# A change to a kernel

A Trainium2 kernel in Tile for eight cores. Each change is traced through the code before it is run; then its result is given, and at the end why.

## The inputs

From the reference program:

~~~python
kernel_name = 'mk_cond_seq_d2_seqx_r2_52c14e'
~~~

The reference program's inputs, by name, type and shape, before any split over the cores:

~~~text
x: bfloat16 [8, 512, 512]
cond_1024: bfloat16 [8, 512]
L0_cond_g1: bfloat16 [512]
L0_cond_w_ada1: bfloat16 [1024, 512]
L0_cond_b_ada1: bfloat16 [1024]
L0_cond_w_qkv: bfloat16 [1536, 512]
L0_cond_b_qkv: bfloat16 [1536]
L0_cond_w_proj: bfloat16 [512, 512]
L0_cond_b_proj: bfloat16 [512]
L0_cond_g2: bfloat16 [512]
L0_cond_w_ada2: bfloat16 [1024, 512]
L0_cond_b_ada2: bfloat16 [1024]
L0_cond_w_fc1: bfloat16 [2048, 512]
L0_cond_b_fc1: bfloat16 [2048]
L0_cond_w_fc2: bfloat16 [512, 2048]
L0_cond_b_fc2: bfloat16 [512]
L1_cond_norm1_w: bfloat16 [512]
L1_cond_film1_w: bfloat16 [512, 1024]
L1_cond_film1_b: bfloat16 [1024]
L1_cond_q_w: bfloat16 [512, 512]
L1_cond_q_b: bfloat16 [512]
L1_cond_k_w: bfloat16 [512, 512]
L1_cond_k_b: bfloat16 [512]
L1_cond_v_w: bfloat16 [512, 512]
L1_cond_v_b: bfloat16 [512]
L1_cond_proj_w: bfloat16 [512, 512]
L1_cond_proj_b: bfloat16 [512]
L1_cond_norm2_w: bfloat16 [512]
L1_cond_film2_w: bfloat16 [512, 1024]
L1_cond_film2_b: bfloat16 [1024]
L1_cond_mlp_w1: bfloat16 [512, 2048]
L1_cond_mlp_b1: bfloat16 [2048]
L1_cond_mlp_w2: bfloat16 [2048, 512]
L1_cond_mlp_b2: bfloat16 [512]
~~~

## The kernel

This version passes the check below. Parts that the changes do not touch are left out, as marked.

~~~python
from contextlib import ExitStack
from concourse import mybir
import concourse.bass as bass
AF = mybir.ActivationFunctionType
ALU = mybir.AluOpType
AX = mybir.AxisListType
BF = mybir.dt.bfloat16
F16 = mybir.dt.float16
F32 = mybir.dt.float32
I16 = mybir.dt.int16
ALL8 = ("core_a", "core_b", "hbm")
AB = ("core_a", "core_b")
GROUPS = [list(range(8))]
def input_shard_spec():
    return {
        "x": (ALL8, None, None),
        "L0_cond_w_ada1": (ALL8, None),
        "L0_cond_b_ada1": (ALL8,),
        "L0_cond_w_ada2": (ALL8, None),
        "L0_cond_b_ada2": (ALL8,),
        "L0_cond_w_qkv": ("hbm", AB),
        "L0_cond_w_proj": ("hbm", AB),
# ... lines 23 to 34 left out
def kernel(tc, ins, outs):
    nc = tc.nc
    out = outs[0]
    V, S, G, T = nc.vector, nc.scalar, nc.gpsimd, nc.tensor
    ET = mybir.EngineType
    L0 = lambda n: ins["L0_cond_" + n]
    L1 = lambda n: ins["L1_cond_" + n]
    with ExitStack() as es:
        es.enter_context(tc.manual_schedule())
        cp = es.enter_context(tc.sbuf_pool(name="cp", bufs=1))
        wp = es.enter_context(tc.sbuf_pool(name="wp", bufs=1))
        rp = es.enter_context(tc.sbuf_pool(name="rp", bufs=1))
        sp = es.enter_context(tc.sbuf_pool(name="sp", bufs=8))
        wk_ = es.enter_context(tc.sbuf_pool(name="wk", bufs=2))
# ... lines 49 to 56 left out
        def gps(dt=F32, n=512):
            return gp.tile([128, n], dt, name="g", tag="g")
        def load(eng, pool, shape, nm, ap):
            t = pool.tile(shape, BF, name=nm)
            eng.dma_start(out=t[:], in_=ap)
            return t
# ... lines 63 to 70 left out
        def brow(nm, ap):
            return load(nc.sync, cp, [128, 512], nm, ap.partition_broadcast(128))
        def after(dma, inst):
            tc.add_manual_dep(dma.ins, inst.ins.name,
                              mybir.DependencyInfo(mybir.DependencyClass.Sync, mybir.DependencyReason.DATA),
                              reason="keep bulk loads behind a small exchange")
        idb = cp.tile([128, 128], BF, name="idb")
        idf = cp.tile([128, 128], F32, name="idf")
        idh = cp.tile([128, 128], F16, name="idh")
        onf = cp.tile([128, 128], F32, name="onf")
        onbb = cp.tile([128, 128], BF, name="onbb")
# ... lines 82 to 89 left out
        cnt = cp.tile([1, 6], F32, name="cnt")
        for i, n in enumerate((1024 * 512, 1536 * 512, 1024 * 512, 512 * 512, 2048 * 512, 2048 * 512)):
            V.memset(cnt[:, i:i + 1], 1.0 / n)
        mhalf = cp.tile([128, 4], F32, name="mhalf")
        V.memset(mhalf[:], -0.5)
        m1536 = cp.tile([128, 1], F32, name="m1536")
        V.memset(m1536[:], -1536.0)
        p1536 = cp.tile([128, 1], F32, name="p1536")
        V.memset(p1536[:], 1536.0)
        selz = cp.tile([128, 4, 32], BF, name="selz")
# ... lines 100 to 102 left out
        bmask = cp.tile([128, 4, 16], BF, name="bmask")
# ... lines 104 to 107 left out
        def rstd_of(ss, n):
            ms = sp.tile([128, 4], F32, name="ms", tag="ms")
            G.tensor_scalar(out=ms[:, :n], in0=ss, scalar1=1e-6, scalar2=None, op0=ALU.add)
            rs = sp.tile([128, 4], F32, name="rstd", tag="rstd")
            G.tensor_tensor(out=rs[:, :n], in0=ms[:, :n], in1=mhalf[:, :n], op=ALU.pow)
            return rs
        def transpose4(src, dst, eng, pool=None):
            ps = (pool or gps)(BF)
            for k in range(4):
                T.transpose(ps[:, 128 * k:128 * k + 128], src[:, 128 * k:128 * k + 128], idb[:])
            v = ps[:].rearrange("p (k c) -> p k c", c=128)
            if eng is S:
                S.activation(dst, v, AF.Copy)
            else:
                V.tensor_copy(dst, v)
        x1a = cp.tile([1, 8, 2], F32, name="x1a")
        x1b = cp.tile([1, 8, 4], F32, name="x1b")
        e1r = st.tile([1, 8, 128], BF, name="e1r")
        e2r = cp.tile([1, 8, 640], BF, name="e2r")
        w1_ = wp.tile([128, 8192], BF, name="w1", tag="w1")
        qkvT = w1_[:, 0:6144].rearrange("p (r f) -> p r f", r=8)
        projT = w1_[:, 6144:8192].rearrange("p (r f) -> p r f", r=8)
        fc1T = wp.tile([128, 8, 1024], BF, name="fc1T", tag="w2")
        fc2T = wp.tile([128, 8, 1024], BF, name="fc2T", tag="w3")
        aw = wp.tile([128, 8, 520], BF, name="aw")
        xdT = rp.tile([128, 4, 512], BF, name="xdT", tag="b")
        turn = [0]
        def sps(dt=F32, n=512):
            turn[0] += 1
            pool, tag = ((ap_, "sc"), (op_, "po"), (ap_, "sc"), (op_, "pz"))[turn[0] % 4]
            return pool.tile([128, n], dt, name="sps", tag=tag)
# ... lines 139 to 144 left out
        with ss_:
            def share(dst, src, i, acq, **kw):
                kw = kw or dict(repeat="R p f -> S p R f")
                inc = cc.remote_dma_broadcast_einops(dst, src, remote_sem=cc.sems[i], **kw)
                cc.wait_inc(cc.sems[i], inc, acquire=[acq])
            junk = st.tile([128, 1024], BF, name="junk")
            acc = st.tile([128, 2], F32, name="acc")
            accb = st.tile([128, 4], F32, name="accb")
            def sums(a, c0, n, dst, i):
                ps = sps()
                T.matmul(ps[0:1, 0:n], onf[:, 0:1], a[:, 0:n], start=True, stop=True)
                x = st.tile([1, 4], F32, name="x1s%d" % i)
                r = V.tensor_tensor(out=x[:, 0:n], in0=ps[0:1, 0:n], in1=cnt[:, c0:c0 + n], op=ALU.mult)
                share(dst[:], x[:, 0:n], i, dst[:])
                return r
            V.tensor_reduce(out=acc[:, 0:1], in_=wa1[:], axis=AX.X, op=ALU.add, apply_absolute_value=True)
            S.activation(junk[:, 0:768], wqkv[:], AF.Abs, accum_out=acc[:, 1:2])
            cm = st.tile([8, 4], F32, name="cm")
# ... lines 163 to 166 left out
            xt = rp.tile([128, 4, 512], BF, name="xt")
            for t in range(0, 4, 2):
                d = nc.sync.dma_start(out=xt[:, t:t + 2],
                                      in_=ins["x"][0].rearrange("(p t) f -> p t f", t=4)[:, t:t + 2])
                if t == 0:
                    after(d, sent_a)
            wq = load(nc.sync, st, [128, 512], "wq", L1("q_w")[:, :])
            wv = load(nc.sync, st, [128, 512], "wv", L1("v_w")[:, :])
            g1b = brow("g1b", L0("g1")[:])
            wk = load(nc.sync, st, [128, 2, 512], "wk", L1("k_w")[:, :].rearrange("(t p) d -> p t d", p=128))
            stg = cp.tile([56, 128], BF, name="stg")
            rows = {}
# ... lines 179 to 183 left out
            ):
                nc.sync.dma_start(out=stg[r0:r0 + n, :], in_=src.rearrange("(r c) -> r c", c=128))
                rows[nm] = r0
                r0 += n
            bb = {}
            for nm, ap in (("ba2", L0("b_ada2")), ("fb1", L1("film1_b")), ("fb2", L1("film2_b"))):
                bb[nm] = load(nc.sync, s2, [8, 128], nm, ap[:].partition_broadcast(8))
            pbh = load(nc.sync, s2, [8, 256], "pbh", L1("proj_b")[:].partition_broadcast(8))
            cqh = st.tile([8, 512], F16, name="cqh")
            cq = st.tile([8, 512], BF, name="cq")
            V.tensor_scalar(out=cqh[:], in0=cc_[:], scalar1=cm[:, 2:3], scalar2=1536.0, op0=ALU.mult, op1=ALU.add)
            V.tensor_scalar(out=cq[:], in0=cqh[:], scalar1=1536.0, scalar2=cm[:, 1:2], op0=ALU.subtract, op1=ALU.mult)
            cT = s2.tile([128, 2, 4, 8], BF, name="cT")
            ps = sps(BF)
# ... lines 198 to 206 left out
            def scales(xr, n, nm):
                ps = sps()
                T.matmul(ps[:, 0:8 * n], onf[0:1, :], xr[:].rearrange("p r f -> p (r f)"), start=True, stop=True)
                isw = cp.tile([128, n], F32, name="isw" + nm)
                sw = cp.tile([128, n], F32, name="sw" + nm)
                V.tensor_reduce(out=isw[:], in_=ps[:, 0:8 * n].rearrange("p (r f) -> p f r", r=8), axis=AX.X,
                                op=ALU.add)
                V.tensor_scalar(out=isw[:], in0=isw[:], scalar1=1e-5, scalar2=None, op0=ALU.max)
                V.reciprocal(sw[:], isw[:])
                return isw, sw
            def tern(w, sc, n, nm, pool=st):
                y = pool.tile([128, n], F16, name="y" + nm)
                V.tensor_scalar(out=y[:], in0=w[:], scalar1=sc, scalar2=1536.0, op0=ALU.mult, op1=ALU.add)
                V.tensor_scalar(out=y[:], in0=y[:], scalar1=1537.0, scalar2=1535.0, op0=ALU.min, op1=ALU.max)
                return y
            def tpost(y, nb):
                ps = sps(F16, 1024)
                for j in range(nb):
                    T.transpose(ps[:, 128 * j:128 * j + 128], y[:, 128 * j:128 * j + 128], idh[:])
                return ps
            def tpevac(ps, nb, dst, eng):
                v = ps[:, 0:128 * nb].rearrange("p (j c) -> p j c", c=128)
                if eng is V:
                    V.tensor_scalar(out=dst, in0=v, scalar1=1536.0, scalar2=None, op0=ALU.subtract)
                else:
                    S.activation(dst, v, AF.Identity, bias=m1536[:, 0:1])
            ssx = st.tile([128, 4], F32, name="ssx")
            for t in range(4):
                S.activation(junk[:, 0:512], xt[:, t], AF.Square, scale=512 ** -0.5, accum_out=ssx[:, t:t + 1])
            rx = rstd_of(ssx[:], 4)
            xn = rp.tile([128, 4, 512], BF, name="xn", tag="a")
            for t in (3, 0, 1, 2):
                S.activation(xn[:, t], xt[:, t], AF.Copy, scale=rx[:, t:t + 1])
            iswa, swa = scales(x1a, 2, "a")
            a1T = st.tile([128, 4, 128], BF, name="a1T")
            pa = tpost(tern(wa1, swa[:, 0:1], 512, "a1"), 4)
            yq = tern(wqkv, swa[:, 1:2], 768, "qkv")
            tpevac(pa, 4, a1T[:], V)
            ps = sps()
            for k in range(4):
                T.matmul(ps[0:8, 0:128], cT[:, 0, k], a1T[:, k], start=(k == 0), stop=(k == 3))
            e1 = st.tile([8, 128], BF, name="e1")
            sent_e1 = V.scalar_tensor_tensor(out=e1[:], in0=ps[0:8, 0:128], scalar=iswa[0:8, 0:1], in1=ba1[:],
                                             op0=ALU.mult, op1=ALU.add)
            share(e1r[:], e1[:], 2, e1r[:], rearrange="R (S p) f -> S p R f")
            qkvS = st.tile([128, 768], BF, name="qkvS")
            tpevac(tpost(yq, 6), 6, qkvS[:].rearrange("p (c j) -> p j c", j=6), V)
            share(qkvT, qkvS[:], 3, w1_[:, 0:6144])
            wpj = s2.tile([128, 4, 256], BF, name="wpj")
            d = nc.sync.dma_start(out=wpj[:], in_=L1("proj_w")[:, :].rearrange("(k p) o -> p k o", p=128))
            after(d, sent_e1)
            fl1 = load(nc.sync, s2, [128, 4, 128], "fl1", L1("film1_w")[:, :].rearrange("(k p) o -> p k o", p=128))
            fl2 = load(nc.sync, s2, [128, 4, 128], "fl2", L1("film2_w")[:, :].rearrange("(k p) o -> p k o", p=128))
            g2b = brow("g2b", L0("g2")[:])
            bvb = brow("bvb", L0("b_qkv")[1024:1536])
            bpb = brow("bpb", L0("b_proj")[:])
            bf2b = brow("bf2b", L0("b_fc2")[:])
            mb2b = brow("mb2b", L1("mlp_b2")[:])
            def tpb(srcs, nm):
                ps = sps(BF, 1024)
                for j, s in enumerate(srcs):
                    T.transpose(ps[:, 128 * j:128 * j + 128], s, idb[:])
                r = s2.tile([128, 128 * len(srcs)], BF, name=nm)
                S.activation(r[:], ps[:, 0:128 * len(srcs)], AF.Copy)
                return r
            blk = lambda w, k: w[:, 128 * k:128 * k + 128]
            wqT = tpb([blk(wq, k) for k in range(4)], "wqT")
            wvT = tpb([blk(wv, k) for k in range(4)], "wvT")
            iswb, swb = scales(x1b, 4, "b")
            projS = st.tile([128, 256], BF, name="projS")
            ypr = tern(wpr, swb[:, 1:2], 256, "pr")
            ppr = tpost(ypr, 2)
            ya2 = tern(wa2, swb[:, 0:1], 512, "a2")
            def modrows(er, gb, nm, pool, eng):
                ps = pool()
                T.matmul(ps[:], onb[0:1, :], er[:, 0:4, 0:128], start=True, stop=True)
                a = cp.tile([128, 512], BF, name="modA" + nm)
# ... lines 284 to 286 left out
                b = cp.tile([128, 512], BF, name="modB" + nm)
                if eng is S:
                    S.activation(b[:], ps[:], AF.Copy)
                else:
                    V.tensor_copy(b[:], ps[:])
                return a, b
            yf1 = tern(wf1, swb[:, 2:3], 1024, "f1")
            ps = sps(BF)
            T.transpose(ps[:, 0:56], stg[:], idb[0:56, 0:56])
            vec = cp.tile([128, 56], F32, name="vec")
            vqb = cp.tile([128, 8], BF, name="vqb")
            V.tensor_copy(vec[:], ps[:, 0:56])
            V.tensor_copy(vqb[:], ps[:, 48:56])
            vrep = s2.tile([128, 4, 8], BF, name="vrep")
            V.tensor_copy(vrep[:], vqb[:, 4:8].unsqueeze(2).to_broadcast([128, 4, 8]))
            A1, B1 = modrows(e1r, g1b, "1", gps, S)
            tpevac(ppr, 2, projS[:].rearrange("p (c j) -> p j c", j=2), S)
            share(projT, projS[:], 4, w1_[:, 6144:8192])
            fc1S = rp.tile([128, 1024], BF, name="fc1S", tag="f0")
            tpevac(tpost(yf1, 8), 8, fc1S[:].rearrange("p (c j) -> p j c", j=8), S)
            share(fc1T[:], fc1S[:], 6, fc1T[:])
            pa2 = tpost(ya2, 4)
            a2T = s2.tile([128, 4, 128], BF, name="a2T")
            tpevac(pa2, 4, a2T[:], S)
            wkT = tpb([wk[:, t, 128 * k:128 * k + 128] for k in range(4) for t in range(2)], "wkT")
            pe2 = ap_.tile([128, 1024], F32, name="pe2", tag="sc")
            paw = ap_.tile([128, 1024], F32, name="paw", tag="sc")
            for k in range(4):
                T.matmul(paw[:, 512:768], blk(wvT, k), wpj[:, k], start=(k == 0), stop=(k == 3))
            for k in range(4):
                T.matmul(pe2[0:8, 512:768], vrep[:, k], wpj[:, k], start=(k == 0), stop=(k == 3))
# ... lines 318 to 322 left out
            for k in range(4):
                T.matmul(paw[:, 0:256], blk(wqT, k), wkT[:, 256 * k:256 * k + 256], start=(k == 0), stop=(k == 3))
            for t in range(2):
                for k in range(4):
                    T.matmul(paw[:, 256 + t:257 + t], wkT[:, 256 * k + 128 * t:256 * k + 128 * t + 128], vqb[:, k:k + 1],
                             start=(k == 0), stop=(k == 3))
            xm = [wk_.tile([128, 512], BF, name="xm", tag="xm", bufs=4) for _ in range(4)]
            mq = [sp.tile([128, 3, 2], F32, name="mq", tag="mq") for _ in range(2)]
            ym = [None] * 4
            def mul_a(t, E=V):
                E.tensor_tensor(out=xm[t][:], in0=xn[:, t], in1=A1[:], op=ALU.mult)
            def add_b(t, E=V):
                E.tensor_tensor(out=xm[t][:], in0=xm[t][:], in1=B1[:], op=ALU.add)
            def amax(t):
                V.tensor_reduce(out=mq[t // 2][:, 0, t % 2:t % 2 + 1], in_=xm[t][:], axis=AX.X, op=ALU.max,
                                apply_absolute_value=True)
            def step(p):
                V.tensor_scalar(out=mq[p][:, 1], in0=mq[p][:, 0], scalar1=1e-5, scalar2=1.0 / 127, op0=ALU.max,
                                op1=ALU.mult)
            def inv(p):
                V.reciprocal(mq[p][:, 2], mq[p][:, 1])
                for t in (2 * p, 2 * p + 1):
                    ym[t] = wk_.tile([128, 512], F16, name="qy", tag="qy", bufs=3)
                    S.activation(ym[t][:], xm[t][:], AF.Identity, scale=mq[p][:, 2, t % 2:t % 2 + 1], bias=p1536[:, 0:1])
            xqs = [None] * 4
            def finq(t):
                xq = xqs[t] = wk_.tile([128, 512], BF, name="xq", tag="xq", bufs=3)
                V.tensor_scalar(out=xq[:], in0=ym[t][:], scalar1=1536.0, scalar2=mq[t // 2][:, 1, t % 2:t % 2 + 1],
                                op0=ALU.subtract, op1=ALU.mult)
            def fint(t, eng):
                transpose4(xqs[t][:], xdT[:, :, 128 * t:128 * t + 128], eng)
            mul_a(3, G)
# ... lines 355 to 370 left out
            finq(1)
            fint(0, V)
            finq(2)
            fint(1, V)
            finq(3)
            fint(2, S)
            WQ = qkvT.rearrange("p (k h) c -> p k (h c)", h=2)
            WP = projT.rearrange("p (k h) c -> p k (h c)", h=2)
            qT = rp.tile([128, 4, 512], BF, name="qT", tag="c")
            kT = rp.tile([128, 4, 512], BF, name="kT", tag="d")
            vv = rp.tile([128, 4, 512], BF, name="vv", tag="e")
            isa = lambda i: iswa[:, i:i + 1]
            isb = lambda i: iswb[:, i:i + 1]
            def proj_q(g, hf):
                tk = slice(256 * hf, 256 * hf + 256)
                ps = gps(n=256)
                for k in range(4):
                    T.matmul(ps[:], WQ[:, k, 128 * g:128 * g + 128], xdT[:, k, tk], start=(k == 0), stop=(k == 3))
                V.tensor_scalar(out=qT[:, g, tk], in0=ps[:], scalar1=isa(1), scalar2=col("bqk", g), op0=ALU.mult,
                                op1=ALU.add)
            def proj_k(g):
                ps = gps()
                for k in range(4):
                    T.matmul(ps[:], WQ[:, k, 512 + 128 * g:640 + 128 * g], xdT[:, k], start=(k == 0), stop=(k == 3))
                    if k == 1:
                        yield
                V.tensor_scalar(out=kT[:, g], in0=ps[:], scalar1=isa(1), scalar2=col("bqk", 4 + g), op0=ALU.mult,
                                op1=ALU.add)
            def proj_v(t, ps):
                for k in range(4):
                    T.matmul(ps[:], xdT[:, k, 128 * t:128 * t + 128], WQ[:, k, 1024:1536], start=(k == 0),
                             stop=(k == 3))
            def evac_v(t, ps):
                V.scalar_tensor_tensor(out=vv[:, t], in0=ps[:], scalar=isa(1), in1=bvb[:], op0=ALU.mult, op1=ALU.add)
            col = lambda nm, i: vec[:, rows[nm] + i:rows[nm] + i + 1]
            vps = [op_.tile([128, 512], F32, name="vps", tag=tg) for tg in ("po", "pz")]
            e2 = s2.tile([8, 640], BF, name="e2")
            aws = s2.tile([128, 520], BF, name="aws")
            V.memset(aws[:, 258:264], 0.0)
            proj_q(0, 0)
            V.tensor_tensor(out=e2[:, 128:256], in0=pe2[0:8, 128:256], in1=bb["fb1"][:], op=ALU.add)
            proj_v(0, vps[0])
            V.tensor_tensor(out=e2[:, 256:384], in0=pe2[0:8, 256:384], in1=bb["fb2"][:], op=ALU.add)
            V.tensor_tensor(out=e2[:, 384:640], in0=pe2[0:8, 512:768], in1=pbh[:], op=ALU.add)
            fint(3, S)
            V.scalar_tensor_tensor(out=e2[:, 0:128], in0=pe2[0:8, 0:128], scalar=iswb[0:8, 0:1], in1=bb["ba2"][:],
                                   op0=ALU.mult, op1=ALU.add)
            share(e2r[:], e2[:], 5, e2r[:], rearrange="R (S p) f -> S p R f")
            proj_v(1, vps[1])
            evac_v(0, vps[0])
            V.tensor_copy(aws[:, 0:258], paw[:, 0:258])
            for _ in proj_k(0):
                pass
            S.activation(aws[:, 264:520], paw[:, 512:768], AF.Copy)
            evac_v(1, vps[1])
            share(aw[:], aws[:], 7, aw[:])
        def values2():
            for t in (2, 3):
                ps = gps()
                proj_v(t, ps)
                evac_v(t, ps)
        yf2 = s2.tile([128, 1024], F16, name="yf2")
        G.tensor_scalar(out=yf2[:], in0=wf2[:], scalar1=swb[:, 3:4], scalar2=1536.0, op0=ALU.mult, op1=ALU.add)
        G.tensor_scalar(out=yf2[:], in0=yf2[:], scalar1=1535.0, scalar2=1537.0, op0=ALU.max, op1=ALU.min)
        def share_fc2():
            fc2S = s2.tile([128, 2, 512], BF, name="fc2S")
            ps = gps(F16, 1024)
            for j in range(8):
                T.transpose(ps[:, 128 * j:128 * j + 128], yf2[:, 128 * j:128 * j + 128], idh[:])
            tpevac(ps, 8, fc2S[:].rearrange("p k (c j) -> p j k c", j=4), S)
            share(fc2T[:], fc2S[:].rearrange("p k f -> p (k f)"), 8, fc2T[:])
        e2b = cp.tile([128, 8, 128], BF, name="e2b")
        bvp = cp.tile([128, 512], BF, name="bvp")
        A2 = cp.tile([128, 512], BF, name="modA2")
        B2 = e2b[:, 4:8].rearrange("p r c -> p (r c)")
        ucol = cp.tile([128, 4], F32, name="ucol")
        fcol = [cp.tile([128, 8], F32, name="fcol%d" % i) for i in range(2)]
        e2d = nc.dram_tensor("e2d", [8, 640], BF, kind="Internal").ap()
        nc.sync.dma_start(out=e2d[:, :], in_=e2r[0:1].rearrange("o r c -> (o r) c"))
        nc.sync.dma_start(out=e2b[:], in_=e2d[:, 0:128].partition_broadcast(128))
        nc.sync.dma_start(out=bvp[:].rearrange("p (r c) -> p r c", r=2), in_=e2d[0:2, 384:640].partition_broadcast(128))
        def second_rows():
            ps = gps()
# ... lines 454 to 464 left out
            V.scalar_tensor_tensor(out=A2[:], in0=e2b[:, 0:4].rearrange("p r c -> p (r c)"), scalar=1.0, in1=g2b[:],
                                   op0=ALU.add, op1=ALU.mult)
            V.tensor_copy(ucol[:].rearrange("p (h t) -> p h t", h=2), aw[:, 0:2, 256:258])
        late = {}
        def keep_warm(n):
            ps = gps()
            for _ in range(n):
                T.matmul(ps[:], idb[:], bvb[:], start=True, stop=True)
        oT = [rp.tile([128, 4, 256], BF, name="oT%d" % i, tag="f%d" % i) for i in range(2)]
        zs = [cp.tile([128, 256], BF, name="zs%d" % i) for i in range(2)]
        odT = rp.tile([128, 4, 512], BF, name="odT", tag="a")
        x1, x2, x3 = [None] * 4, [None] * 4, [None] * 4
        xdT2 = rp.tile([128, 4, 512], BF, name="xdT2", tag="b")
        SC0 = 32 ** -0.5
        def sumsq(xs):
            n = len(xs)
            ss = sp.tile([128, 2], F32, name="ss", tag="ss")
            for i, x in enumerate(xs):
                j = wk_.tile([128, 512], BF, name="sqj", tag="qj")
                S.activation(j[:], x[:], AF.Square, scale=512 ** -0.5, accum_out=ss[:, i:i + 1])
            return rstd_of(ss[:, 0:n], n)
        def quant2(xs, dsts):
            m = sp.tile([128, 3, 2], F32, name="q2", tag="q2")
# ... lines 488 to 492 left out
            for i, x in enumerate(xs):
                y = wk_.tile([128, 512], F16, name="qy", tag="qy", bufs=3)
                V.tensor_scalar(out=y[:], in0=x[:], scalar1=m[:, 2, i:i + 1], scalar2=1536.0, op0=ALU.mult, op1=ALU.add)
                ys.append(y)
            for i, y in enumerate(ys):
                V.tensor_scalar(out=dsts[i][:], in0=y[:], scalar1=1536.0, scalar2=m[:, 1, i:i + 1], op0=ALU.subtract,
                                op1=ALU.mult)
        def attn_pair(hf, pool, E=V):
            ts = (2 * hf, 2 * hf + 1)
            tt = lambda t: slice(128 * t, 128 * t + 128)
            def t4(x):
                ps = pool(BF)
                for k in range(4):
                    T.transpose(ps[:, 128 * k:128 * k + 128], x[:, 128 * k:128 * k + 128], idb[:])
                return ps
            def evac(dst, pss):
                for t, ps in zip(ts, pss):
                    v = ps[:].rearrange("p (k c) -> p k c", c=128)
                    if E is S:
                        S.activation(dst[:, :, tt(t)], v, AF.Copy)
                    else:
                        V.tensor_copy(dst[:, :, tt(t)], v)
            pzs, xb = [], []
            for i, t in enumerate(ts):
# ... lines 517 to 522 left out
                x = res.tile([128, 512], F32, name="res", tag="res")
# ... lines 524 to 526 left out
            rz = sp.tile([128, 2, 4, 4], F32, name="rz", tag="rz")
# ... lines 528 to 532 left out
            for i in range(2):
                o = wk_.tile([128, 512], BF, name="ot", tag="ot")
# ... lines 535 to 540 left out
            oq = [wk_.tile([128, 512], BF, name="oq", tag="oq") for _ in ts]
# ... lines 542 to 556 left out
            for i, t in enumerate(ts):
                x1[t] = res.tile([128, 512], F32, name="res", tag="res")
# ... lines 559 to 561 left out
            xm = [wk_.tile([128, 512], BF, name="xm", tag="xm", bufs=4) for _ in ts]
# ... lines 563 to 568 left out
            xq = [wk_.tile([128, 512], BF, name="xq", tag="xq", bufs=3) for _ in ts]
# ... lines 570 to 579 left out
        P = {}
        def scores(e):
            hf, g, kp, pr = units[e]
            sc = ap_.tile([128, 2, 2, 256], F32, name="sc", tag="sc")
            for kt in range(2):
                for j in range(2):
                    h = 32 * (2 * pr + j)
                    k0 = 128 * (2 * kp + kt)
                    T.matmul(sc[:, j, kt], kT[h:h + 32, g, k0:k0 + 128], qT[h:h + 32, g, 256 * hf:256 * hf + 256],
                             start=True, stop=True)
            P[e] = pp.tile([128, 2, 2, 256], BF, name="pt", tag="pt")
            S.activation(P[e][:], sc[:], AF.Exp, scale=SC0)
        pacc = {}
        def av(e):
            hf, g, kp, pr = units[e]
            if kp == 0 and pr == 0:
                pacc["o"] = op_.tile([128, 256], F32, name="po", tag="po")
                if g == 0:
                    pacc["z"] = op_.tile([128, 256], F32, name="pz", tag="pz")
            po, pz = pacc["o"], pacc["z"]
            for k2 in range(2):
                kt = 2 * kp + k2
                for j in range(2):
                    h = 2 * pr + j
                    T.matmul(po[32 * h:32 * h + 32, :], vv[:, kt, 128 * g + 32 * h:128 * g + 32 * h + 32], P[e][:, j, k2],
                             start=(kt == 0), stop=(kt == 3))
                for j in range(2):
                    z = 32 * ((2 * pr + j + 2) % 4)
                    T.matmul(pz[z:z + 32, :], selz[:, g], P[e][:, j, k2], start=(kt == 0 and g == 0),
                             stop=(kt == 3 and g == 3))
            if (kp, pr) == (1, 1):
                S.activation(oT[hf][:, g], po[:], AF.Copy)
                if g == 3:
                    V.tensor_copy(zs[hf][:], pz[:])
        nrm = cp.tile([16, 4], F32, name="nrm")
        def norms(src, n, i, c):
            ps = gp.tile([16, 512], F32, name="g", tag="g")
            for g in range(4):
                T.matmul(ps[:, 0:n], bmask[:, g], sqs[src, g][:, c], start=(g == 0), stop=(g == 3))
            V.tensor_reduce(out=nrm[:, i:i + 1], in_=ps[:, 0:n], axis=AX.X, op=ALU.max)
        sqs = {}
        def square(src, g, c):
            if (src, g) not in sqs:
                sqs[src, g] = pp.tile([128, 512], BF, name="sq", tag="sq", bufs=8)
            G.tensor_tensor(out=sqs[src, g][:, c], in0=(qT, kT)[src][:, g, c], in1=(qT, kT)[src][:, g, c], op=ALU.mult)
        def guard_flag(hf):
            c = slice(256 * hf, 256 * hf + 256)
            norms(0, 256, 0, c)
            yield
            if hf == 0:
                norms(1, 512, 1, slice(0, 512))
                yield
            V.tensor_tensor(out=nrm[:, 2:3], in0=nrm[:, 0:1], in1=nrm[:, 1:2], op=ALU.mult)
            ps = gp.tile([1, 16], F32, name="g", tag="g")
            T.transpose(ps[:], nrm[:, 2:3], idf[0:16, 0:16])
            V.tensor_reduce(out=nrm[0:1, 3:4], in_=ps[:], axis=AX.X, op=ALU.max)
            flag = cp.tile([1, 1], mybir.dt.int32, name="flag%d" % hf)
            V.tensor_scalar(out=flag[:], in0=nrm[0:1, 3:4], scalar1=64.0 * 64.0 * 32.0, scalar2=None, op0=ALU.is_gt)
            late["flag", hf] = flag
        def true_max(hf):
            fl = nc.values_load(late["flag", hf][:], min_val=0, max_val=1,
                                skip_runtime_bounds_check_because="is_gt gives 0 or 1")
            flat = lambda t: t[:].rearrange("p g c -> p (g c)")
            with tc.If(fl > 0, preferred_fallthrough_block=False):
                V.memset(zs[hf][:], 1.0)
                with tc.For_i(0, 4) as g, tc.For_i(0, 2) as t:
                    qg = fb.tile([128, 128], BF, name="qg", tag="qg")
                    V.tensor_copy(qg[:], flat(qT)[:, bass.ds(g * 512 + t * 128 + 256 * hf, 128)])
                    kg = fb.tile([128, 512], BF, name="kg", tag="kg")
                    V.tensor_copy(kg[:], flat(kT)[:, bass.ds(g * 512, 512)])
                    vg = fb.tile([128, 4, 128], BF, name="vg", tag="vg")
                    V.tensor_copy(vg[:], vv[:, :, bass.ds(g * 128, 128)])
                    og = fb.tile([128, 128], BF, name="og", tag="og")
                    for h in range(4):
                        hp = slice(32 * h, 32 * h + 32)
                        ps = gps()
                        T.matmul(ps[:], qg[hp, :], kg[hp, :], start=True, stop=True)
                        m = fb.tile([128, 4], F32, name="fm", tag="fm")
                        V.tensor_reduce(out=m[:, 0:1], in_=ps[:], axis=AX.X, op=ALU.max)
                        V.tensor_scalar(out=m[:, 1:2], in0=m[:, 0:1], scalar1=-SC0, scalar2=None, op0=ALU.mult)
                        p = fb.tile([128, 512], BF, name="fp", tag="fp")
                        S.activation(p[:], ps[:], AF.Exp, bias=m[:, 1:2], scale=SC0, accum_out=m[:, 2:3])
                        V.reciprocal(m[:, 3:4], m[:, 2:3])
                        V.tensor_scalar(out=p[:], in0=p[:], scalar1=m[:, 3:4], scalar2=None, op0=ALU.mult)
                        pT = fb.tile([128, 4, 128], BF, name="fpT", tag="fpT")
# ... lines 665 to 671 left out
        def seq(*fs):
            for f in fs:
                r = f()
                if r is not None:
                    yield from r
                yield
        qa, qb = slice(0, 256), slice(256, 512)
        rows2 = second_rows()
        gA, gB = guard_flag(0), guard_flag(1)
        oA, oB = attn_pair(0, gps), attn_pair(1, lambda *a: gps6(*a))
        def kproj(g):
            for _ in proj_k(g):
                pass
            square(1, g, slice(0, 512))
        def qproj(g, hf):
            proj_q(g, hf)
            square(0, g, (qa, qb)[hf])
        go_ = lambda g: (lambda: next(g, None))
        plan = {
            0: [values2], 1: [lambda: kproj(1)], 2: [lambda: qproj(1, 0)], 4: [lambda: kproj(2)],
            5: [lambda: qproj(2, 0)], 6: [go_(rows2)], 7: [go_(rows2)], 8: [lambda: kproj(3)], 9: [lambda: qproj(3, 0)],
            10: [go_(rows2)], 11: [go_(gA)], 12: [go_(gA)], 13: [go_(gA)], 14: [lambda: qproj(0, 1)],
            15: [lambda: qproj(1, 1), share_fc2],
            16: [lambda: qproj(2, 1)], 17: [go_(oA)], 18: [go_(oA), go_(oA), lambda: qproj(3, 1)],
            22: [go_(oA), go_(oA)], 23: [go_(oA), go_(gB)], 24: [go_(oA), go_(gB)], 25: [go_(oA), go_(oA)], 27: [go_(oA)],
        }
        n = len(units)
        scores(0)
        square(0, 0, qa)
        square(1, 0, slice(0, 512))
        for e in range(n):
            if e + 1 < n:
                scores(e + 1)
            for f in plan.get(e, ()):
                f()
            if e > 0:
                av(e - 1)
            if e == 16:
                for _ in rows2:
                    pass
                cstack.close()
                true_max(0)
        av(n - 1)
        for f in (gB, oA):
            for _ in f:
                pass
        keep_warm(3)
        true_max(1)
        att.close()
        g6 = es.enter_context(tc.psum_pool(name="g6", bufs=6, reuse_waits="tile"))
        hp_ = es.enter_context(tc.sbuf_pool(name="hp", bufs=1, reuse_waits="tile"))
        def gps6(dt=F32, n=512):
            return g6.tile([128, n], dt, name="g6", tag="g6")
        F1 = fc1T[:].rearrange("p (k h) c -> p k (h c)", h=2)
        F2 = fc2T[:].rearrange("p r (k c) -> p (r k) c", k=2)
        hT = [None, None]
        hm = [None, None]
        trs = [None, None]
        def fc(hf, W, src, bias, scale, absmax):
            tk = slice(256 * hf, 256 * hf + 256)
            hT[hf] = hp_.tile([128, 16, 256], BF, name="hT", tag="hT%d" % hf)
            if absmax:
                trs[hf] = hp_.tile([128, 4, 256], BF, name="tr", tag="tr", bufs=2)
            for j in range(16):
                ps = gps6(n=256)
                for k in range(4):
                    T.matmul(ps[:], W[:, k, 128 * j:128 * j + 128], src[:, k, tk], start=(k == 0), stop=(k == 3))
                if scale is None:
                    S.activation(hT[hf][:, j], ps[:], AF.Gelu, bias=col(bias, j))
                else:
                    S.activation(hT[hf][:, j], ps[:], AF.Gelu, bias=col(bias, j), scale=scale)
                yield
        def habs(hf, c):
            ab = trs[hf]
            if c > 0:
                ab = hp_.tile([128, 4, 256], BF, name="ab", tag="ab", bufs=2)
            V.tensor_scalar(out=ab[:].bitcast(I16), in0=hT[hf][:, 4 * c:4 * c + 4].bitcast(I16), scalar1=0x7FFF,
                            scalar2=None, op0=ALU.bitwise_and)
            if c > 0:
                V.tensor_tensor(out=trs[hf][:], in0=trs[hf][:], in1=ab[:], op=ALU.max)
        def hquant(hf):
# ... lines 753 to 760 left out
            m = hm[hf] = sp.tile([128, 8], F32, name="hm", tag="hm")
# ... lines 762 to 764 left out
            sq = sp.tile([128, 2], BF, name="hs", tag="hs")
            V.tensor_copy(sq[:], m[:, 4:6])
            dg = [wk_.tile([128, 128], BF, name="dg", tag="dg") for _ in range(2)]
# ... lines 768 to 774 left out
            sb = wk_.tile([128, 256], BF, name="sb", tag="sb")
# ... lines 776 to 779 left out
            for c in range(4):
                hy = hp_.tile([128, 4, 256], F16, name="hy", tag="hy", bufs=2)
                hc = hT[hf][:, 4 * c:4 * c + 4]
                V.tensor_tensor(out=hy[:], in0=hc, in1=sb[:].unsqueeze(1).to_broadcast([128, 4, 256]), op=ALU.mult)
                V.tensor_scalar(out=hc, in0=hy[:], scalar1=12582912.0, scalar2=12582912.0, op0=ALU.add, op1=ALU.subtract)
                yield
        def fc2(t):
            hf, i = t // 2, t % 2
            ps = gps6()
            for j in range(16):
                T.matmul(ps[:], hT[hf][:, j, 128 * i:128 * i + 128], F2[:, j], start=(j == 0), stop=(j == 15))
                if j % 4 == 3:
                    yield
            x2[t] = res.tile([128, 512], F32, name="res", tag="res")
            V.scalar_tensor_tensor(out=x2[t][:], in0=ps[:], scalar=hm[hf][:, 6 + i:7 + i], in1=x1[t][:], op0=ALU.mult,
                                   op1=ALU.add)
        hT1 = rp.tile([128, 4, 512], BF, name="hT1", tag="c")
        hT2 = rp.tile([128, 4, 512], BF, name="hT2", tag="b")
        def filmed(x, t, dst, f):
            rs = sumsq([x])
            yield
            xn_ = wk_.tile([128, 512], BF, name="xnf", tag="xn1")
            V.tensor_scalar(out=xn_[:], in0=x[:], scalar1=rs[:, 0:1], scalar2=None, op0=ALU.mult)
            yield
            ps = gps(BF)
            for k in range(4):
                T.transpose(ps[:, 128 * k:128 * k + 128], xn_[:, 128 * k:128 * k + 128], idb[:])
            for k in range(4):
                V.tensor_scalar(out=dst[:, k, 128 * t:128 * t + 128], in0=ps[:, 128 * k:128 * k + 128],
                                scalar1=f[:, k:k + 1], scalar2=f[:, 4 + k:5 + k], op0=ALU.mult, op1=ALU.add)
        TT = rp.tile([128, 4, 512], BF, name="TT", tag="d")
        vp = rp.tile([128, 4, 512], BF, name="vp", tag="e")
        def l1_tt(hf):
            tk = slice(256 * hf, 256 * hf + 256)
            for g in range(4):
                ps = gps6(n=256)
                for k in range(4):
                    T.matmul(ps[:], aw[:, 2 * k + g // 2, 128 * (g % 2):128 * (g % 2) + 128], hT1[:, k, tk],
                             start=(k == 0), stop=(k == 3))
                S.activation(TT[:, g, tk], ps[:], AF.Identity, bias=ucol[:, g:g + 1])
        def l1_vp(t):
            ps = gps6()
            for k in range(4):
                T.matmul(ps[:], hT1[:, k, 128 * t:128 * t + 128], aw[:, 2 * k:2 * k + 2, 264:520], start=(k == 0),
                         stop=(k == 3))
            S.activation(vp[:, t], ps[:], AF.Copy)
            G.tensor_tensor(out=x2[t][:], in0=x2[t][:], in1=bvp[:], op=ALU.add)
        def l1_attn(t):
            ps = gps6()
            for g in range(4):
                T.matmul(ps[:], TT[:, g, 128 * t:128 * t + 128], hT1[:, g], start=(g == 0), stop=(g == 3))
            sc = 512 ** -0.5
            m = sp.tile([128, 4], F32, name="am", tag="am")
            V.tensor_reduce(out=m[:, 0:1], in_=ps[:], axis=AX.X, op=ALU.max)
            V.tensor_scalar(out=m[:, 1:2], in0=m[:, 0:1], scalar1=-sc, scalar2=None, op0=ALU.mult)
            p = wk_.tile([128, 512], BF, name="p1", tag="p1")
            S.activation(p[:], ps[:], AF.Exp, bias=m[:, 1:2], scale=sc, accum_out=m[:, 2:3])
            yield
            V.reciprocal(m[:, 3:4], m[:, 2:3])
            pT = wk_.tile([128, 4, 128], BF, name="pT", tag="pT")
            transpose4(p[:], pT[:], V)
            yield
            po = gps6()
            for kt in range(4):
                T.matmul(po[:], pT[:, kt], vp[:, kt], start=(kt == 0), stop=(kt == 3))
            x3[t] = res.tile([128, 512], F32, name="res", tag="res")
            V.scalar_tensor_tensor(out=x3[t][:], in0=po[:], scalar=m[:, 3:4], in1=x2[t][:], op0=ALU.mult, op1=ALU.add)
        def mlp1_out(t):
            hf, i = t // 2, t % 2
            ps = gps6()
            for j in range(16):
                T.matmul(ps[:], hT[hf][:, j, 128 * i:128 * i + 128], m2[:, j], start=(j == 0), stop=(j == 15))
                if j % 4 == 3:
                    yield
            ot = wk_.tile([128, 512], BF, name="fo", tag="fo")
            V.tensor_tensor(out=ot[:], in0=ps[:], in1=x3[t][:], op=ALU.add)
            ga = gab[:, t % 2]
            with tc.collective(replica_groups=GROUPS, shared_outs=[ga], sems=1) as c2:
                inc = c2.remote_dma_broadcast_einops(ga, ot[:], remote_sem=c2.sems[0],
                                                     repeat="R p f -> S p R f")
                c2.wait_inc(c2.sems[0], inc, acquire=[ga])
            nc.sync.dma_start(out=out.rearrange("b (p t) f -> p b t f", t=4)[:, :, t], in_=ga)
        m1 = wp.tile([128, 4, 2048], BF, name="m1", tag="w1")
        m2 = wp.tile([128, 16, 512], BF, name="m2", tag="w2")
        gab = wp.tile([128, 2, 8, 512], BF, name="gab", tag="w3")
        def go(main, *others):
            i = 0
            for _ in main:
                for g, at in others:
                    for a in at:
                        if a == i:
                            next(g, None)
                i += 1
            for g, at in others:
                for a in at:
                    if a >= i:
                        next(g, None)
        for _ in range(3):
            next(oB)
        def each(f, *args):
            for a in args:
                f(*a)
                yield
        bA, bB = each(habs, *[(0, c) for c in range(4)]), each(habs, *[(1, c) for c in range(4)])
        go(fc(0, F1, xdT2, "bf1", isb(2), True), (bA, (4,)), (oB, (6, 7, 7, 8, 9, 9)), (bA, (9,)), (oB, (11,)))
        keep_warm(14)
        for f in (oB, bA):
            for _ in f:
                pass
        for h in range(2):
            nc.sync.dma_start(out=m1[:, :, 1024 * h:1024 * h + 1024],
                              in_=L1("mlp_w1")[:, 1024 * h:1024 * h + 1024].rearrange("(k p) f -> p k f", p=128))
        hA, hB = hquant(0), hquant(1)
        next(hA)
        go(fc(1, F1, xdT2, "bf1", isb(2), True), (hA, (3, 3, 7, 7, 8, 9, 10, 11)), (bB, (11,)), (hA, (12,)), (bB, (13, 15)))
        for f in (hA, bB):
            for _ in f:
                pass
        for h in range(2):
            nc.sync.dma_start(out=m2[:, 8 * h:8 * h + 8],
                              in_=L1("mlp_w2")[1024 * h:1024 * h + 1024, :].rearrange("(k p) f -> p k f", p=128))
        next(hB)
        go(fc2(0), (hB, (3, 3)))
        fm = [filmed(x2[0], 0, hT1, fcol[0])]
        next(fm[0])
        go(fc2(1), (hB, (1, 1, 2, 2, 2, 3)), (fm[0], (3,)))
        for _ in hB:
            pass
        fm.append(filmed(x2[1], 1, hT1, fcol[0]))
        go(fc2(2), (fm[0], (0,)), (fm[1], (0, 2)))
        fm.append(filmed(x2[2], 2, hT1, fcol[0]))
        go(fc2(3), (fm[1], (0,)), (fm[2], (0, 2)))
        fm.append(filmed(x2[3], 3, hT1, fcol[0]))
        next(fm[3])
        for _ in fm[0], fm[1]:
            for _ in _:
                pass
        l1_tt(0)
        for _ in fm[2]:
            pass
        for t in range(3):
            l1_vp(t)
        for _ in fm[3]:
            pass
        at = [l1_attn(t) for t in range(4)]
        next(at[0])
        next(at[1])
        l1_tt(1)
        next(at[0])
        l1_vp(3)
        next(at[0], None)
        fl = [filmed(x3[0], 0, hT2, fcol[1])]
        next(fl[0])
        next(at[1])
        next(at[2])
        next(at[1], None)
        fl.append(filmed(x3[1], 1, hT2, fcol[1]))
        next(fl[1])
        next(at[3])
        next(fl[0])
        next(at[2])
        next(fl[1])
        next(at[2], None)
        fl.append(filmed(x3[2], 2, hT2, fcol[1]))
        next(fl[2])
        next(fl[0], None)
        next(at[3])
        next(fl[1], None)
        next(at[3], None)
        fl.append(filmed(x3[3], 3, hT2, fcol[1]))
        next(fl[3])
        def bias2(t):
            G.tensor_tensor(out=x3[t][:], in0=x3[t][:], in1=mb2b[:], op=ALU.add)
        go(fc(0, m1, hT2, "mb1", None, False), (fl[2], (2, 4)), (fl[3], (5, 7)))
        for t in range(4):
            bias2(t)
        for _ in mlp1_out(0):
            pass
        for _ in mlp1_out(1):
            pass
        for _ in fc(1, m1, hT2, "mb1", None, False):
            pass
        for _ in mlp1_out(2):
            pass
        for _ in mlp1_out(3):
            pass
~~~

## The check

Each version is built for the chip and then run in the instruction-level simulator with its race detector on. The run must end, and the outputs must be finite and agree with the reference within bounds. A version can fail by a data race, a semaphore race, a deadlock, NaN or inf, wrong values, a read of memory that it has not written, or a refusal by the build. The simulator fills memory that was never written with NaN and refuses most reads of bytes that still belong to an earlier tile. Tile gives a tile its slot at its first write; tiles of one tag take their slots in the order in which the code first writes them, while other ready work may be reordered; a deadlock over slots is found when the kernel is built.

## Change 1, to the kernel above

~~~diff
--- before.py
+++ after.py
@@ -227,9 +227,8 @@
             def tpevac(ps, nb, dst, eng):
                 v = ps[:, 0:128 * nb].rearrange("p (j c) -> p j c", c=128)
                 if eng is V:
-                    V.tensor_scalar(out=dst, in0=v, scalar1=1536.0, scalar2=None, op0=ALU.subtract)
-                else:
-                    S.activation(dst, v, AF.Identity, bias=m1536[:, 0:1])
+                    return V.tensor_scalar(out=dst, in0=v, scalar1=1536.0, scalar2=None, op0=ALU.subtract)
+                return S.activation(dst, v, AF.Identity, bias=m1536[:, 0:1])
             ssx = st.tile([128, 4], F32, name="ssx")
             for t in range(4):
                 S.activation(junk[:, 0:512], xt[:, t], AF.Square, scale=512 ** -0.5, accum_out=ssx[:, t:t + 1])
@@ -250,11 +249,11 @@
                                              op0=ALU.mult, op1=ALU.add)
             share(e1r[:], e1[:], 2, e1r[:], rearrange="R (S p) f -> S p R f")
             qkvS = st.tile([128, 768], BF, name="qkvS")
-            tpevac(tpost(yq, 6), 6, qkvS[:].rearrange("p (c j) -> p j c", j=6), V)
+            sent_qkv = tpevac(tpost(yq, 6), 6, qkvS[:].rearrange("p (c j) -> p j c", j=6), V)
             share(qkvT, qkvS[:], 3, w1_[:, 0:6144])
             wpj = s2.tile([128, 4, 256], BF, name="wpj")
             d = nc.sync.dma_start(out=wpj[:], in_=L1("proj_w")[:, :].rearrange("(k p) o -> p k o", p=128))
-            after(d, sent_e1)
+            after(d, sent_qkv)
             fl1 = load(nc.sync, s2, [128, 4, 128], "fl1", L1("film1_w")[:, :].rearrange("(k p) o -> p k o", p=128))
             fl2 = load(nc.sync, s2, [128, 4, 128], "fl2", L1("film2_w")[:, :].rearrange("(k p) o -> p k o", p=128))
             g2b = brow("g2b", L0("g2")[:])
@@ -374,6 +373,7 @@
             fint(1, V)
             finq(3)
             fint(2, S)
+            fint(3, S)
             WQ = qkvT.rearrange("p (k h) c -> p k (h c)", h=2)
             WP = projT.rearrange("p (k h) c -> p k (h c)", h=2)
             qT = rp.tile([128, 4, 512], BF, name="qT", tag="c")
@@ -408,27 +408,27 @@
             aws = s2.tile([128, 520], BF, name="aws")
             V.memset(aws[:, 258:264], 0.0)
             proj_q(0, 0)
+            for _ in proj_k(0):
+                pass
+            proj_v(0, vps[0])
             V.tensor_tensor(out=e2[:, 128:256], in0=pe2[0:8, 128:256], in1=bb["fb1"][:], op=ALU.add)
-            proj_v(0, vps[0])
             V.tensor_tensor(out=e2[:, 256:384], in0=pe2[0:8, 256:384], in1=bb["fb2"][:], op=ALU.add)
             V.tensor_tensor(out=e2[:, 384:640], in0=pe2[0:8, 512:768], in1=pbh[:], op=ALU.add)
-            fint(3, S)
             V.scalar_tensor_tensor(out=e2[:, 0:128], in0=pe2[0:8, 0:128], scalar=iswb[0:8, 0:1], in1=bb["ba2"][:],
                                    op0=ALU.mult, op1=ALU.add)
             share(e2r[:], e2[:], 5, e2r[:], rearrange="R (S p) f -> S p R f")
+            S.activation(aws[:, 0:258], paw[:, 0:258], AF.Copy)
+            S.activation(aws[:, 264:520], paw[:, 512:768], AF.Copy)
+            share(aw[:], aws[:], 7, aw[:])
+            evac_v(0, vps[0])
+        def values2():
             proj_v(1, vps[1])
-            evac_v(0, vps[0])
-            V.tensor_copy(aws[:, 0:258], paw[:, 0:258])
-            for _ in proj_k(0):
-                pass
-            S.activation(aws[:, 264:520], paw[:, 512:768], AF.Copy)
             evac_v(1, vps[1])
-            share(aw[:], aws[:], 7, aw[:])
-        def values2():
             for t in (2, 3):
                 ps = gps()
                 proj_v(t, ps)
                 evac_v(t, ps)
+                yield
         yf2 = s2.tile([128, 1024], F16, name="yf2")
         G.tensor_scalar(out=yf2[:], in0=wf2[:], scalar1=swb[:, 3:4], scalar2=1536.0, op0=ALU.mult, op1=ALU.add)
         G.tensor_scalar(out=yf2[:], in0=yf2[:], scalar1=1535.0, scalar2=1537.0, op0=ALU.max, op1=ALU.min)
@@ -686,14 +686,16 @@
         def qproj(g, hf):
             proj_q(g, hf)
             square(0, g, (qa, qb)[hf])
+        vals = values2()
         go_ = lambda g: (lambda: next(g, None))
         plan = {
-            0: [values2], 1: [lambda: kproj(1)], 2: [lambda: qproj(1, 0)], 4: [lambda: kproj(2)],
+            0: [go_(vals)], 1: [lambda: kproj(1)], 2: [lambda: qproj(1, 0), go_(vals)], 4: [lambda: kproj(2)],
             5: [lambda: qproj(2, 0)], 6: [go_(rows2)], 7: [go_(rows2)], 8: [lambda: kproj(3)], 9: [lambda: qproj(3, 0)],
             10: [go_(rows2)], 11: [go_(gA)], 12: [go_(gA)], 13: [go_(gA)], 14: [lambda: qproj(0, 1)],
             15: [lambda: qproj(1, 1), share_fc2],
             16: [lambda: qproj(2, 1)], 17: [go_(oA)], 18: [go_(oA), go_(oA), lambda: qproj(3, 1)],
             22: [go_(oA), go_(oA)], 23: [go_(oA), go_(gB)], 24: [go_(oA), go_(gB)], 25: [go_(oA), go_(oA)], 27: [go_(oA)],
+            29: [lambda: keep_warm(2)], 30: [lambda: keep_warm(2)],
         }
         n = len(units)
         scores(0)
@@ -704,8 +706,12 @@
                 scores(e + 1)
             for f in plan.get(e, ()):
                 f()
-            if e > 0:
+            if e % 2 == 1:
+                if e not in (1, 17):
+                    av(e - 2)
                 av(e - 1)
+            if e == 16:
+                av(15)
             if e == 16:
                 for _ in rows2:
                     pass
@@ -846,22 +852,28 @@
             V.scalar_tensor_tensor(out=x3[t][:], in0=po[:], scalar=m[:, 3:4], in1=x2[t][:], op0=ALU.mult, op1=ALU.add)
         def mlp1_out(t):
             hf, i = t // 2, t % 2
-            ps = gps6()
-            for j in range(16):
-                T.matmul(ps[:], hT[hf][:, j, 128 * i:128 * i + 128], m2[:, j], start=(j == 0), stop=(j == 15))
-                if j % 4 == 3:
-                    yield
-            ot = wk_.tile([128, 512], BF, name="fo", tag="fo")
-            V.tensor_tensor(out=ot[:], in0=ps[:], in1=x3[t][:], op=ALU.add)
-            ga = gab[:, t % 2]
-            with tc.collective(replica_groups=GROUPS, shared_outs=[ga], sems=1) as c2:
-                inc = c2.remote_dma_broadcast_einops(ga, ot[:], remote_sem=c2.sems[0],
-                                                     repeat="R p f -> S p R f")
-                c2.wait_inc(c2.sems[0], inc, acquire=[ga])
-            nc.sync.dma_start(out=out.rearrange("b (p t) f -> p b t f", t=4)[:, :, t], in_=ga)
+            ov = out.rearrange("b (p t) f -> p b t f", t=4)
+            for c in ((slice(0, 512),) if t < 3 else (slice(0, 256), slice(256, 512))):
+                n = c.stop - c.start
+                ps = gps6(n=n)
+                for j in range(16):
+                    T.matmul(ps[:], hT[hf][:, j, 128 * i:128 * i + 128], m2[:, j, c], start=(j == 0), stop=(j == 15))
+                    if j % 4 == 3:
+                        yield
+                ot = wk_.tile([128, n], BF, name="fo", tag="fo%d" % n)
+                V.tensor_tensor(out=ot[:], in0=ps[:], in1=x3[t][:, c], op=ALU.add)
+                ga = gas[t][c.start // 256]
+                with tc.collective(replica_groups=GROUPS, shared_outs=[ga], sems=1) as c2:
+                    inc = c2.remote_dma_broadcast_einops(ga, ot[:], remote_sem=c2.sems[0],
+                                                         repeat="R p f -> S p R f")
+                    c2.wait_inc(c2.sems[0], inc, acquire=[ga])
+                nc.sync.dma_start(out=ov[:, :, t, c], in_=ga)
         m1 = wp.tile([128, 4, 2048], BF, name="m1", tag="w1")
         m2 = wp.tile([128, 16, 512], BF, name="m2", tag="w2")
-        gab = wp.tile([128, 2, 8, 512], BF, name="gab", tag="w3")
+        gab = wp.tile([128, 8192], BF, name="gab", tag="w3")
+        big = lambda i: gab[:, 4096 * i:4096 * i + 4096].rearrange("p (r f) -> p r f", r=8)
+        half = lambda i: gab[:, 2048 * i:2048 * i + 2048].rearrange("p (r f) -> p r f", r=8)
+        gas = [[big(0)], [big(1)], [big(0)], [half(2), half(3)]]
         def go(main, *others):
             i = 0
             for _ in main:
@@ -902,11 +914,12 @@
         go(fc2(0), (hB, (3, 3)))
         fm = [filmed(x2[0], 0, hT1, fcol[0])]
         next(fm[0])
-        go(fc2(1), (hB, (1, 1, 2, 2, 2, 3)), (fm[0], (3,)))
+        go(fc2(1), (hB, (1, 1, 2, 2, 2, 3)))
         for _ in hB:
             pass
+        next(fm[0])
         fm.append(filmed(x2[1], 1, hT1, fcol[0]))
-        go(fc2(2), (fm[0], (0,)), (fm[1], (0, 2)))
+        go(fc2(2), (fm[0], (1,)), (fm[1], (0, 2)))
         fm.append(filmed(x2[2], 2, hT1, fcol[0]))
         go(fc2(3), (fm[1], (0,)), (fm[2], (0, 2)))
         fm.append(filmed(x2[3], 3, hT1, fcol[0]))
~~~

### Trace

1. Hunks in order.
 - `tpevac` now returns its instruction.
 - The manual dependency of the `wpj` load moves from `sent_e1` to `sent_qkv`.
 - `fint(3, S)` moves up (tag "g", `xdT`).
 - The tail of the `ss_` block is reordered: `proj_k(0)` is earlier, `aws[:, 0:258]` is copied by S instead of V, and `proj_v(1)`/`evac_v(1)` (`vps[1]`, tag "pz") move into `values2`.
 - `values2` becomes a generator, stepped at e = 0 and 2.
 - `keep_warm(2)` is added at e = 29 and 30 (tag "g").
 - `av` runs in pairs (tags "pt", "po", "pz").
 - `mlp1_out` splits t = 3 into two halves (tags "fo512", "fo256", "g6"; five collectives instead of four).
 - `gab` becomes flat, with views in `gas`.
 - The steps of `fm[0]` move later.

2. `after(d, sent_qkv)`. Can the sync queue now block something that `sent_qkv` needs? `sent_qkv` reads `tpost(yq, 6)`. `yq` comes from `wqkv`, already read by `S.activation(junk[:, 0:768], wqkv[:], ...)`, and from `swa`, made from share 0. The loads right behind `d` (`fl1`, `fl2`, `g2b`, `bvb`, `bpb`, `bf2b`, `mb2b`) feed later work only. The returned object is of the same kind as `sent_e1`, a V instruction with `.ins`. No cycle.

3. `fint(3, S)` follows `finq(3)`, which writes `xqs[3]`. `proj_k(0)` reads `xdT[:, k]` for all 512 columns, so it needs all four transposes. They now precede `proj_q(0, 0)` in the text, and `proj_k` comes after. The generator's single `yield` at k == 1 is drained by `for _ in proj_k(0)`.

4. `S.activation(aws[:, 0:258], paw[:, 0:258], AF.Copy)` reads fp32 PSUM and writes bf16 SBUF, which the Trainium skill allows ScalarE. Columns 0:256 and 256:258 of `paw` are written by the `wqT`/`wkT` matmuls; columns 512:768 by `wvT`. Columns 258:264 of `aws` come from `V.memset`, so `aws` is whole before `share(aw[:], aws[:], 7, aw[:])`. V reads `pe2`, a different live tile in different banks, so the two readers do not meet. `scores(0)` and `scores(1)` come later under tag "sc"; S issues these copies ahead of its Exp work, so the slots come free.

5. Does share 5, now behind the evacuation of `kT`, wait on itself? V's `kT` write needs `qkvT`, filled by share 3. Share 3 was sent by every core before its T or V reaches this point. No core needs share 5 to finish share 3.

6. `vps[1]` is created in the `ss_` block but first written at e = 0. The next "pz" tile is `pacc["z"]`, first written in `av(0)` at e = 1. `evac_v(1, vps[1])` is issued before that. `qkvT` lies in `w1_` (pool `wp`), and `bvb` and `iswa` in `cp`, all still alive.

7. `vals`: the first `next` does t = 1 and t = 2, then yields. The second, at e = 2, does t = 3 and yields after its evacuation. `av(0)` at e = 1 has kp = 0 and reads `vv` 0 and 1, written. `av(1)` and `av(2)` run at e = 3, after all four are written. No third step is owed.

8. The `av` schedule by hand: e = 1 gives 0; e = 3 gives 1, 2; e = 5 gives 3, 4; e = 15 gives 13, 14; e = 16 gives 15; e = 17 gives 16 only; e = 19 gives 17, 18; e = 31 gives 29, 30; then `av(n - 1)`. With 32 units (2 halves, 4 groups, 2 × 2) each runs once and in order, so the accumulation flags still open and close each group. `av(15)` precedes `true_max(0)`, so `oT[0]` and `zs[0]` are written before the step that may replace them and before `oA` at e = 17.

9. Slots of "pt". At e = 3, `scores(4)` precedes `av(1)`, so P[1] to P[4] are alive; the old order had three alive. The `bufs` of `pp` stands in lines left out. With four or more, nothing changes. With three, Exp of unit 4 on S waits for `av(1)` on T. T has already issued the scores matmuls, which need only an "sc" slot freed by Exp 2, so T proceeds to `av(1)`.

10. Is there a T-to-S-to-T cycle with "po"? At e = 5, T runs `av(3)`, S copies `oT` behind Exp 6, and `av(4)` may wait for that copy. Exp 6 with three slots needs P[3], released by `av(3)`. It closes. At e = 15, `share_fc2` leaves only an S evacuation behind Exp 16, and `av(13)` takes no "g" tile. At e = 23 and 25, steps of `attn_pair` (partly left out) run between the scores and `av`. If `pp` had three slots and T there waited for S work of the same trip, a cycle could form. The printed lines do not decide this.

11. `keep_warm(2)`: bf16 `idb` by `bvb` into a fresh "g" tile, start and stop set, no reader. `gp` is still open, since `filmed` uses `gps` later.

12. `gab` is 8192 bf16 = 16,384 bytes, as before. `big(0)` is 0:4096, `big(1)` 4096:8192, `half(2)` 4096:6144, `half(3)` 6144:8192. For t = 3, c.start // 256 is 0 then 1, choosing `half(2)` then `half(3)`. Each is [128, 8, 256], matching `ot` [128, 256] broadcast over 8 and `ov[:, :, t, c]` = [128, 8, 256].

13. Can a peer write `half(2)` while the t = 1 store still reads `big(1)`? Both are views of one tile with overlapping bytes, and `shared_outs=[ga]` ties the collective to them. Reuse of the second half at t = 3 existed before with the same protection. The two halves are disjoint, so the second needs no order against the first.

14. The matmul `m2[:, j, c]` has 256 columns and each half starts its own `gps6` tile. The add's operands are `ps` [128, 256] and `x3[t][:, c]`. The new tag adds 2 × 512 bytes in `wk`; the SBUF total cannot be formed.

15. `fm[0]`: step 1 before `fc2(1)`; step 2 by `next(fm[0])`, which ends at the second `yield` and so raises nothing; step 3 at i = 1 of `fc2(2)`. `fm[1]` takes steps 1 and 2 at i = 0 and 2, with `x2[1]` set when `fc2(1)` finished. `hT1` is complete for columns 0:256 before `l1_tt(0)`. `hquant(1)` (partly left out) is drained by `for _ in hB` before `fc2(2)` reads `hT[1]`.

16. No printed line yields a failure. The riskiest new access is the fourth live `pt` tile; the printed S and T orders close it, because `av(e - 2)` needs nothing from the Exp that waits on it. What stays open is the hidden slot count combined with `attn_pair`, which would give a deadlock. The likelier result is a pass.

Verdict before the run: it passes the check (chance of passing: 73 in 100).

### Result

The version passed the check.

## Why change 1 passed

A near version read memory that it had not written, or went out of bounds:

~~~text
concourse.bass_interp.WorkerFailure: Worker process crashed during simulation: 1 (exit code 1), 2 (exit code 1), 3 (exit code 1), 4 (exit code 1), 5 (exit code 1), 6 (exit code 1), 8 (exit code 1)
Worker 1 raised RuntimeError: Attempt to read data for sbuf tensor qT_524 (id: 102) accessed memory that's uninitialized
(The other workers' errors are in this exception's `raised`, and on stderr.)
~~~

From that version to this one:

~~~diff
--- before.py
+++ after.py
@@ -690,5 +690,5 @@
         go_ = lambda g: (lambda: next(g, None))
         plan = {
-            0: [go_(vals)], 1: [go_(vals)], 2: [lambda: kproj(1)], 3: [lambda: qproj(1, 0)], 4: [lambda: kproj(2)],
+            0: [go_(vals)], 1: [lambda: kproj(1)], 2: [lambda: qproj(1, 0), go_(vals)], 4: [lambda: kproj(2)],
             5: [lambda: qproj(2, 0)], 6: [go_(rows2)], 7: [go_(rows2)], 8: [lambda: kproj(3)], 9: [lambda: qproj(3, 0)],
             10: [go_(rows2)], 11: [go_(gA)], 12: [go_(gA)], 13: [go_(gA)], 14: [lambda: qproj(0, 1)],
~~~

The version holds because each group of `qT` is written before the scores that read it. In the main loop `scores(e + 1)` is issued before the entries of `plan[e]`, so `scores(4)`, the first unit of g = 1, goes out at e = 3 (four units per group, hf 0; the list `units` is not printed). What `scores(4)` reads must therefore be written by a `plan` entry at e = 2 or earlier. The passing line has `1: [lambda: kproj(1)], 2: [lambda: qproj(1, 0), go_(vals)]`.

The near version had `2: [lambda: kproj(1)], 3: [lambda: qproj(1, 0)]`. There `kT` group 1 was in time, but the `qproj(1, 0)` write of `qT` came after the scores matmul that reads `qT[h:h + 32, g, ...]`. A read that precedes its write in the code gets no dependency on it, and the simulator refused it: `sbuf tensor qT_524 ... accessed memory that's uninitialized`. The message names the tensor; that the reader is the matmul of `scores(4)` is likely. The rule comes from the code's order and from the message.

The moved step `go_(vals)` also keeps its limit: `vv` for t = 3 is written at e = 2, and `av(1)` and `av(2)` come at e = 3.

On a chip. No chip run of this version is shown, and a pass in the simulator leaves that open.

The trace in hindsight. The forecast was right, but one of the tightest limits in the edited `plan`, which change 1 itself leaves as it was, was not traced. Step 7 settled `vv` against the paired `av` calls, which is half of that line's work; the order of `qproj(1, 0)` against `scores(4)`, which the near version broke, was never tested. Steps 8 to 10 recount well: one `av` per unit, and four live `pt` tiles at e = 3 against three before. They rest on the unprinted `units` list and `pp` slot count, and step 10 also on `attn_pair`. Step 13 leaned on "existed before with the same protection". The pass settles the slot doubt of steps 9 and 10 for the build, and the reuse of `gab` in the simulator.

To carry over. When work is moved between trips of a software-pipelined loop, write down for each moved producer the trip at which its first reader is issued, counting the one-trip lead of `scores(e + 1)` over `plan[e]`.
